# A change to a kernel

A Trainium2 kernel in raw Bass. Each change is traced through the code before it is run; then its result is given, and at the end why.

## The inputs

The reference program's inputs, by name, type and shape:

~~~text
L0_attn_x: float32 [8, 256, 128]
L0_attn_Wq: float32 [128, 128]
L0_attn_Wk: float32 [128, 128]
L0_attn_Wv: float32 [128, 128]
L0_attn_Wo: float32 [128, 128]
L0_attn_lq1: float32 [8]
L0_attn_lk1: float32 [8]
L0_attn_lq2: float32 [8]
L0_attn_lk2: float32 [8]
L0_ffn_Wr: float32 [128, 8]
L0_ffn_br: float32 [8]
L0_ffn_W1: float32 [8, 128, 512]
L0_ffn_b1: float32 [8, 512]
L0_ffn_g1: float32 [8, 512]
L0_ffn_be1: float32 [8, 512]
L0_ffn_W2: float32 [8, 512, 128]
L0_ffn_b2: float32 [8, 128]
L0_ffn_g2: float32 [8, 128]
L0_ffn_be2: float32 [8, 128]
~~~

## The kernel

This version passes the check below. Parts that the changes do not touch are left out, as marked.

~~~python
from contextlib import ExitStack
import math
import concourse.bass as bass
from concourse import mybir
F32 = mybir.dt.float32
BF16 = mybir.dt.bfloat16
I32 = mybir.dt.int32
U32 = mybir.dt.uint32
ALU = mybir.AluOpType
ACT = mybir.ActivationFunctionType
X = mybir.AxisListType.X
P = 128
BATCH, SEQ, DIM = 8, 256, 128
TOK = BATCH * SEQ
TT = TOK // P
NE, TOPK, FF = 8, 2, 512
FC = FF // P
SLOT_TILES = TOPK * TOK // P + NE - 1
PAIRS = (SLOT_TILES + 1) // 2
EPS = 1e-5
BIG = 3.0e38
HEADS, HD, SUB = 8, 8, 16
VD = DIM // HEADS
SLOTS, MAXSLOT = 8, 6
LAMBDA_INIT = 0.8 - 0.6 * math.exp(-0.3 * 6)
GUARD = 2.0 ** 60
A_STEPS, B_STEPS, D_STEPS = 8, 3, 5
PACK = 8
# ... lines 29 to 34 stand in the diff
TABLES = (0, 2 * AHEAD, SLOT_TILES)
def experts(eng, eid, n, count):
    v = eng.value_load(eid[0:1, bass.ds(n, 1)], min_val=0, max_val=NE ** PACK - 1)
    return [(v >> (3 * k)) & (NE - 1) for k in range(count)]
# ... lines 39 to 51 left out
        self.eng, self.sem, self.base, self.n = eng, sem, 0, 0
    def start(self, base, n=0):
        self.base, self.n = base, n
# ... lines 55 to 63 left out
    def start(self, base, n=0):
        pass
def build(nc, x, Wq, Wk, Wv, Wo, lq1, lk1, lq2, lk2, Wr, br, W1, b1, g1, be1, W2, b2, g2, be2, out, stages=("f1", "at", "f2")):
    with ExitStack() as ctx:
# ... lines 68 to 71 left out
        banks = ctx.enter_context(nc.psum_tensor("bank", [P, 8, 512], F32))
        bank = [banks[:, i, :] for i in range(8)]
        quad = banks[:, 3:7, :]
        xn_dram = nc.dram_tensor("xn_scratch", [TOK, DIM], F32).ap()
        y_dram = nc.dram_tensor("y_scratch", [YBASE + TOPK * TOK + 40 * P, DIM], F32).ap()
        xr_dram = nc.dram_tensor("xr_scratch", [NE * TOK + (NE - 1) * P, ROW], F32).ap()
        xs = sb("xs", [P, TT, DIM])
        row_buf = [sb(f"row_buf{i}", [P, HALF * TOPK * ROW]) for i in range(2)]
        xn = row_buf[0][:, 0:TT * DIM].rearrange("p (t d) -> p t d", d=DIM)
        w1s = sb("w1s", [P, NE * FF])
        early = sb("early", [P, HEADS * 2 * 3 * P])
# ... lines 83 to 99 left out
        gsum = sb("gsum", [P, TT * NE])
# ... lines 101 to 106 left out
        ident = sb("ident", [P, P])
# ... lines 108 to 111 left out
        before = sb("before", [P, P], BF16)
# ... lines 113 to 126 left out
        oh = sb("oh", [P, TOPK, TT, NE])
        m12 = sb("m12", [P, TOPK, TT])
        mw = sb("mw", [P, TT])
        picked = sb("picked", [P, TT, NE], BF16)
        gate = sb("gate", [P, TOPK, TT])
# ... lines 132 to 138 left out
        posf = sb("posf", [P, TOPK * TT])
        posi = sb("posi", [P, TOPK * TT], U32)
# ... lines 141 to 182 left out
        yo = sb("yo", [P, 2, 2, DIM])
        yk4 = sb("yk4", [P, 2 * YRING, TOPK, DIM])
        ysum = sb("ysum", [P, 2, DIM])
        s_ld_x = sem("s_ld_x")
        s_ld_w = sem("s_ld_w")
# ... lines 188 to 202 left out
        s_w2c = sem("s_w2c")
# ... lines 204 to 239 left out
        diag8 = early[:, 0:TT * P].rearrange("p (t k e) -> p t k e", k=TOPK, e=P)
        yk_last = early[:, TT * P:].rearrange("p (t k e) -> p t k e", k=TOPK, e=P)
        prob = early[:].rearrange("p (g s e) -> p g s e", g=HEADS, s=2)
# ... lines 243 to 247 left out
        orr = sb("orr", [P, 2 * HEADS])
        vnew = sb("vnew", [P, 2, DIM])
        oT = sb("oT", [P, 2 * P])
# ... lines 251 to 256 stand in the diff
                  "dest yld0 yld1 pcomb comb lstep gsum gTp gTc be2 be2a")
        sems = {k: {n: sem(f"{k}_{n}") for n in f"{names[k]} {common}".split()} for k in stages if k != "at"}
        block = ctx.enter_context(nc.Block())
# ... lines 260 to 262 left out
        EMPTIED = 16 + 16 * (NE + 1)
        def landed(b):
            return (b // 2 + b % 2) * ROWS
        def first_row(t, k):
            u = TOPK * t + k
            return sems["f1"][f"xg{u}"], 16 * len(range(u, SLOT_TILES, 4)) + 16
        def loads(b):
            ring = (sems["f2"]["yld0"], sems["f2"]["yld1"], sems["f1"]["dest"], s_ld_w2)
            return ring[b % 4], 16 * (b // 4 + 1) + (16 if b % 4 == 3 else 0)
        def moe_sync(sp, S, first):
            if first:
                sp.wait_ge(S["xn"], TT)
                sp.dma_start(xn_dram.rearrange("(p t) d -> p t d", p=P), xn).then_inc(S["xnst"], 16)
            if first:
# ... lines 277 to 283 stand in the diff
                return
            for d in range(BATCH - 2):
                second_copies(sp, S, d)
            for q in range(2):
                load_tiles(sp, S, q)
            sp.wait_ge(S["yst0"], 16 * PAIRS)
            sp.wait_ge(S["yst1"], 16 * (SLOT_TILES - PAIRS))
            rows_y = y_dram[YBASE:YBASE + TOPK * TOK, :].rearrange("(p a) d -> p a d", p=P)
# ... lines 292 to 299 left out
        def load_tiles(sp, S, q):
# ... lines 301 to 305 left out
            for n in range(a, b):
# ... lines 307 to 310 left out
                    sp.wait_ge(S["dest"], p - 1)
                sp.dma_start(xgw[:, n % 4, :], xr_dram[bass.ds(v, P), :]).then_inc(S[f"xg{n % 4}"], 16)
        SCATTERED_BY = (0, 10, TT)
# ... lines 314 to 321 stand in the diff
        def second_copies(sp, S, d):
            sp.wait_ge(S["xn"], 2 * d + 2)
            sp.wait_ge(sems["f1"]["xnst"], EMPTIED + 16 * d)
            r = rows_of[d // 4][:, 2 * (d % 4):2 * (d % 4) + 2, :, 0:DIM]
            sp.dma_start(r[:, :, 1, :], r[:, :, 0, :]).then_inc(sems["f1"]["xnst"], 16)
        def row_numbers(pool, half):
            return pool.iota(rows_of[half][:, :, :, DIM], pattern=[[TOPK, HALF], [1, TOPK]], base=YBASE + TOPK * HALF * half,
                             channel_multiplier=TOPK * TT, allow_small_or_imprecise_dtypes=True)
        def scatter(pool, S, t):
            pool.wait_ge(S["pos"], 2 * (t // 2) + 2)
            pool.wait_ge(S["xn"], t + 1)
            if t == 0:
                pool.wait_ge(sems["f1"]["xnst"], EMPTIED)
            if t == HALF:
                pool.wait_ge(S["base"], 6)
            for k in range(TOPK):
                if k and t < 12:
                    pool.wait_ge(sems["f1"]["xnst"], EMPTIED + 16 * (t // 2 + 1))
                c = k * TT + t
                pool.indirect_dma_start(out=xr_dram, out_offset=bass.IndirectOffsetOnAxis(ap=slot2[:, c:c + 1], axis=0),
                                        in_=rows_of[t // HALF][:, t % HALF, k, :], in_offset=None
                                        ).then_inc(scattered(sum(t >= n for n in SCATTERED_BY[1:]))[0], 16)
        def moe_gpsimd(pool, S, first):
            if not first:
                tiles = [range(min(2, SLOT_TILES - 2 * p)) for p in range(PAIRS)]
# ... lines 347 to 353 left out
                def outgoing(p):
                    pool.wait_ge(S["dest"], p + 1)
                    pool.wait_ge(S["yf"], p + 1)
                    for j in tiles[p]:
                        pool.indirect_dma_start(out=y_dram, out_offset=bass.IndirectOffsetOnAxis(ap=dest_u[:, 2 * p + j:2 * p + j + 1], axis=0),
                                                in_=yo[:, p % 2, j, :], in_offset=None).then_inc(S[f"yst{p % 2}"], 16)
# ... lines 360 to 372 left out
                for p in range(2, PAIRS):
                    outgoing(p)
                    if p + 4 < PAIRS:
# ... lines 376 to 380 left out
            pool.wait_ge(S["xnst"], 16)
            pool.wait_ge(S["slot"], 1)
            def gather(n, u):
                pool.indirect_dma_start(out=xg[:, u, :], out_offset=None, in_=xn_dram,
                                        in_offset=bass.IndirectOffsetOnAxis(ap=slot_u[:, n:n + 1], axis=0)
                                        ).then_inc(S[f"xg{u}"], 16)
            tiles = [range(min(2, SLOT_TILES - 2 * p)) for p in range(PAIRS)]
# ... lines 388 to 393 left out
            F = sems["f2"]
            pool.wait_ge(s_colc, 2 + NE)
            pool.memset(row_buf[1][:], 0.0).then_inc(F["base"], 1)
            pool.wait_ge(F["base"], 1)
            pool.memset(row_buf[1][:].rearrange("p (c w) -> p c w", w=ROW)[:, :, DIM], NOWHERE).then_inc(F["base"], 1)
            pool.iota(spare, pattern=[[P, 40]], base=YBASE + TOPK * TOK, channel_multiplier=1,
                      allow_small_or_imprecise_dtypes=True).then_inc(F["base"], 1)
            for p in range(PAIRS - 4):
                pool.wait_ge(S["xTp"], p + 3)
                for j in tiles[p + 4]:
# ... lines 404 to 412 stand in the diff
            st(pool.tensor_copy(parts[:, 0, :], brb[:]))
            st(pool.tensor_tensor(left, brb[:], parts[:, 0, :], ALU.subtract))
            st(pool.tensor_copy(parts[:, 1, :], left))
            st(pool.tensor_tensor(left, left, parts[:, 1, :], ALU.subtract))
            st(pool.tensor_copy(parts[:, 2, :], left))
            for j in range(3):
                st(pool.tensor_scalar(parts[:, j, :], parts[:, j, :], ident[:, j:j + 1], None, ALU.mult))
            st(pool.tensor_tensor(parts[:, 3, :], parts[:, 0, :], parts[:, 1, :], ALU.add))
            st(pool.tensor_tensor(parts[:, 3, :], parts[:, 3, :], parts[:, 2, :], ALU.add))
        def turned_rows(act, S, g, first):
            act.wait_ge(S["xnTp"], g + 1)
            if g == 3:
                act.wait_ge(S["lgp"], 1)
            act.copy(turned_slot(g), turn_bank(g)[:].rearrange("p (a b) -> p a b", a=4)).then_inc(S["xnTc"], 1)
# ... lines 427 to 433 left out
        def turned_batch(act, S, d):
            act.wait_ge(S["xnTp"], d + 1)
            if d >= 2:
                act.wait_ge(S["lgp"], d - 1)
            act.copy(xnT[:, d % 2, 0:2, :], routing_banks(d)[0].rearrange("p (a b) -> p a b", a=2)).then_inc(S["xnTc"], 1)
        def turn_batch(pe, S, d):
# ... lines 440 to 443 left out
            last.then_inc(S["xnTp"], 1)
        def batch_logits(pe, S, d):
            if d == 0:
                pe.wait_ge(s_mask, NMASK + NBIAS)
            pe.wait_ge(S["xnTc"], d + 1)
# ... lines 449 to 473 left out
        def batch_marks(dve, S, step, d):
# ... lines 475 to 481 left out
            dve.tensor_tensor(picks[:, d, 1:3, :], oh[:, 0, t2, :], oh[:, 1, t2, :], ALU.add).then_inc(S["picked"], 1)
# ... lines 483 to 520 left out
        def deviations(act, S, g, n=2):
# ... lines 522 to 524 left out
        def pair_banks(S):
            return (bank[0], (1, 3)) if S is sems["f1"] else (bank[2], (3, 3))
        def scalar_pair(act, S, first):
# ... lines 528 to 533 left out
            def relu(m, u, k=2):
# ... lines 535 to 538 left out
                act.activation(hh[:, u, 0:k, :], banks[:, h_at[u]:h_at[u] + k, :], ACT.Relu).then_inc(S["relu"], 1)
            def copy_hT(n, u, k=2):
# ... lines 541 to 543 left out
                act.copy(hT[:, u, 0:k, :], banks[:, 5:5 + k, :]).then_inc(S["hTc"], 1)
# ... lines 545 to 550 left out
            def finish(m, u, k=2):
# ... lines 552 to 556 left out
                last.then_inc(S["yf"], 1)
            return copy_xT, relu, copy_hT, sqrt1, sqrt2, finish
        def moe_scalar(act, S, first):
            if first:
                act.activation(spad, eps_c[:], ACT.Sqrt)
            if first:
                deviations(act, S, 0, 4)
                for g in range(1, 4):
                    deviations(act, S, g, 4)
                    turned_rows(act, S, g - 1, first)
                    if g == 1:
                        act.wait_ge(s_cols, 1)
                        act.copy(cols[:], bank[6][:, 0:96]).then_inc(s_colc, 1)
                        act.wait_ge(s_cols, 2)
                        act.copy(be2p[:], bank[7][:, 0:DIM]).then_inc(s_colc, 1)
# ... lines 572 to 591 left out
            def gates_turned():
                act.wait_ge(S["gTp"], 1)
                act.copy(gsT[:], gates_bank(first)).then_inc(S["gTc"], 1)
            if first:
                gates_turned()
            copy_xT, relu, copy_hT, sqrt1, sqrt2, finish = scalar_pair(act, S, first)
            def body(n, u, kx=2, kh=2, k=2, lag=True):
# ... lines 599 to 604 left out
                if kh:
                    relu(n + 1, 1 - u, kh)
                if lag:
                    finish(n - 1, 1 - u)
            if first:
                copy_xT(0, 0)
                own_rows(act, 1)
                def own_b2(h):
                    act.wait_ge(s_b2m, h + 1)
                    act.copy(b2p[:, 512 * h:512 * h + 512], bank[6 + h][:]).then_inc(s_mixed, 1)
                own_b2(0)
                relu(0, 0)
# ... lines 617 to 623 left out
            with act.Fori(1 if first else AHEAD // 2, PAIRS // 2 - 2) as i:
                for u in range(2):
                    body(i * 2 + u, u)
            left = [min(2, max(0, SLOT_TILES - 2 * p)) for p in range(PAIRS + 2)]
            for n in range(PAIRS - 4, PAIRS):
# ... lines 629 to 634 stand in the diff
                gate_diagonals(act, (4, 5, 12, 13))
        def turn_rows(pe, S, g, first):
            pe.wait_ge(S["xn"], 4 * g + 4)
            for j in range(4):
                last = pe.transpose(turn_bank(g)[:, j * P:(j + 1) * P], xn[:, 4 * g + j, :], ident[:])
            last.then_inc(S["xnTp"], 1)
        def logits(pe, S, g, first):
            pe.wait_ge(S["xnTc"], g + 1)
# ... lines 643 to 646 left out
        def tensor_pair(pe, S):
            x_at, h_at = pair_banks(S)
            def turn_x(m, i, u, k=2):
                if not (isinstance(m, int) and m == 0):
                    pe.wait_ge(S["xTc"], m)
                for j in range(k):
                    pe.wait_ge(S[f"xg{2 * u + j}"], i * 16 + 16)
                    last = pe.transpose(x_at[:, j * P:j * P + P], xg[:, 2 * u + j, :], ident[:])
                last.then_inc(S["xTp"], 1)
            def hidden(m, u, es):
                pe.wait_ge(S["xTc"], m + 1)
                if h_at[0] == h_at[1]:
                    if not (isinstance(m, int) and m == 0):
                        pe.wait_ge(S["relu"], m)
                elif not (isinstance(m, int) and m < 2):
                    pe.wait_ge(S["relu"], m - 1)
                for j, e in enumerate(es):
                    last = pe.matmul(bank[h_at[u] + j][:], xT[:, u, j, :], w1s[:, bass.ds(e * FF, FF)], start=True, stop=True)
                last.then_inc(S["h"], 1)
            def turn_h(n, u, k=2):
                pe.wait_ge(S["relu"], n + 1)
# ... lines 668 to 683 left out
        def moe_tensor(pe, S, first):
            def keep_warm(n, bk):
                for _ in range(n):
                    pe.matmul(bank[bk][:], ones16[:], iota_rep[:, 0:64, :].rearrange("p a b -> p (a b)"), start=True, stop=True)
            if first:
                turn_rows(pe, S, 0, first)
                pe.wait_ge(s_ld_w, 16 * 7)
                pe.wait_ge(s_const, N_REP)
                pe.transpose(bank[6][:, 0:96], rows, ident[0:96, 0:96]).then_inc(s_cols, 1)
# ... lines 693 to 706 left out
                for t in range(TT - 2, -1, -1):
                    w = TT - 1 - t
                    pe.matmul(bank[3][:, (t + 1) * NE:TT * NE].rearrange("p (a b) -> p a b", b=NE), ones16[:],
                              picked[:, t:t + 1, :].to_broadcast([P, w, NE]), start=False, stop=(t == 0),
                              skip_group_check=(t > 0))
# ... lines 712 to 716 left out
                for c in range(TOPK * TT):
                    if c % 16 == 0:
                        pe.wait_ge(S["oh"], c // 16 + 1)
# ... lines 720 to 725 left out
            def turn_gates():
                pe.wait_ge(S["gsum"], 1)
                pe.transpose(gates_bank(first), gsum[:], ident[:]).then_inc(S["gTp"], 1)
# ... lines 729 to 732 left out
            def body(n, i, u, e, kx=2, kh=2, k=2):
                turn_h(n, u, k)
                if kx:
# ... lines 736 to 742 stand in the diff
                pe.wait_ge(s_mixed, h + 1)
                pe.matmul(bank[3 + h][:], sel17[:, 0, :], wmix[:, 512 * h:512 * h + 512], start=True, stop=True).then_inc(s_wmix, 1)
                pe.matmul(bank[6 + h][:], sel17[:, 1, :], wmix[:, 512 * h:512 * h + 512], start=True, stop=True).then_inc(s_b2m, 1)
            if first:
# ... lines 747 to 758 left out
                pe.wait_ge(s_w2c, 2)
# ... lines 760 to 763 left out
            with pe.Fori(1 if first else AHEAD // 2, PAIRS // 2 - 2) as i:
# ... lines 765 to 767 left out
            left = [min(2, max(0, SLOT_TILES - 2 * p)) for p in range(PAIRS + 2)]
            e = experts(pe, eid, 2 * PAIRS - 8, 7)
            pe.wait_ge(s_be2x, 3)
            for n in range(PAIRS - 4, PAIRS):
                if n == PAIRS - 3 and not first:
                    turn_gates()
                if n == PAIRS - 1:
                    pe.wait_ge(S["gTc"], 1)
# ... lines 776 to 786 stand in the diff
            for t in range(a, b):
                dve.wait_ge(sems["f1"]["lstep"], (0 if S is sems["f1"] else TT + 4 * PAIRS) + t + 1)
                dve.bn_aggr(mv[:, t, :], stats[:, t, :]).then_inc(S["mv"], 1)
        def row_norm(dve, S, step, a, b, n):
# ... lines 791 to 793 left out
                dve.tensor_scalar(xn[:, t, :], xs[:, t, :], mv[:, t, 0:1], rstd[:, t:t + 1],
                                  ALU.subtract, ALU.mult).then_inc(S["xn"], 1)
        def moe_vector(dve, S, step, first):
            if first:
# ... lines 798 to 803 stand in the diff
                step(dve.tensor_scalar(neg_lam[:], neg_lam[:], -LAMBDA_INIT, None, ALU.add))
                center_weights(dve, step)
            expert_loop_vector(dve, S, step, first)
        def pack_experts(dve, S, step, a, b):
            a = max(a - PACK + 1, 0)
            n = b - a
            step(dve.tensor_scalar(eidf[:], eidf[:], float(NE - 1), None, ALU.min))
            two, four = ecmp[:, 0:6, :].rearrange("p a b -> p (a b)"), ecmp[:, 6:12, :].rearrange("p a b -> p (a b)")
            step(dve.scalar_tensor_tensor(two[:, 0:46], eidf[:, 1:47], float(NE), eidf[:, 0:46], ALU.mult, ALU.add))
            step(dve.scalar_tensor_tensor(four[:, 0:44], two[:, 2:46], float(NE ** 2), two[:, 0:44], ALU.mult, ALU.add))
            dve.scalar_tensor_tensor(eid[:, a:b], four[:, a + 4:b + 4], float(NE ** 4), four[:, a:b], ALU.mult, ALU.add).then_inc(S["eid"], 1)
        def tile_table(dve, S, step, q):
# ... lines 816 to 818 left out
            if q == 0:
                step(dve.memset(eidf[:], float(NE - 1)))
# ... lines 821 to 829 left out
            step(dve.tensor_tensor(ecmp[:, 0:n], tile_iota[0:1, 0:n, None].to_broadcast(shape), end[0:1, None, :].to_broadcast(shape), ALU.is_ge))
            step.begin(dve.tensor_reduce(eidf[:, a:b], ecmp[:, 0:n], X, ALU.add))
            gaps = (ecmp[:, 24:24 + n] if q == 0 else early[0:1, 0:n * NE].rearrange("p (a b) -> p a b", b=NE))
# ... lines 833 to 835 left out
            dve.scalar_tensor_tensor(addr[:, a:b], begun, float(P), first_at[:, 0:n], ALU.mult, ALU.add).then_inc(S["slot"], 1)
# ... lines 837 to 849 left out
        def gates(dve, S, step):
# ... lines 851 to 856 left out
            dve.tensor_tensor(gsum[:], gmix[:, 0].rearrange("p t a -> p (t a)"), gmix[:, 1].rearrange("p t a -> p (t a)"),
                              ALU.add).then_inc(S["gsum"], 1)
# ... lines 859 to 865 left out
        def first_routing(dve, S, step):
# ... lines 867 to 889 left out
            dve.tensor_tensor(picked[:], oh[:, 0], oh[:, 1], ALU.add).then_inc(S["picked"], 1)
            dve.tensor_tensor(mw[:], m12[:, 1, :], m12[:, 0, :], ALU.subtract).then_inc(S["top"], 1)
# ... lines 892 to 906 left out
            for q in range(2):
# ... lines 908 to 915 left out
                dve.tensor_scalar(oh_hi[:, 1, :, c], oh_hi[:, 1, :, c], row_id[:], None, ALU.mult).then_inc(S["oh"], 1)
# ... lines 917 to 929 left out
        def vector_pair(dve, S, steps):
            ls = steps(dve, S["lstep"])
            PER, BEFORE = 4, TT if S is sems["f1"] else 0
            def stats1(m, u, k=2):
                dve.wait_ge(S["relu"], m + 1)
# ... lines 935 to 965 left out
            def y_norm(m, u, es):
# ... lines 967 to 969 left out
                if not (isinstance(m, int) and m < 2):
                    dve.wait_ge(S["yf"], m - 1)
# ... lines 972 to 980 left out
        def expert_loop_vector(dve, S, step, first):
# ... lines 982 to 989 left out
            left = [min(2, max(0, SLOT_TILES - 2 * p)) for p in range(PAIRS + 2)]
# ... lines 991 to 995 left out
            with dve.Fori(1 if first else AHEAD // 2, PAIRS // 2 - 2) as i:
# ... lines 997 to 1001 left out
            e = experts(dve, eid, 2 * PAIRS - 10, 8)
            for n in range(PAIRS - 4, PAIRS):
                body(n, n % 2, e[2 * (n - PAIRS + 4):2 * (n - PAIRS + 4) + 2], k=left[n], kh=left[n + 1])
# ... lines 1005 to 1012 stand in the diff
                gate_diagonals(dve, (6, 7, 14, 15))
        PE_BATCHES = (2, 3, 6, 7)
        COMBINED = (4, 8, 13, 13, 12, 17, 18, 18)
# ... lines 1016 to 1020 left out
        def gate_diagonals(eng, tiles):
            eng.wait_ge(sems["f2"]["gsum"], 1)
            for t in tiles:
                for k in range(TOPK):
                    g = gate[:, k, t:t + 1]
                    if eng is nc.scalar:
                        last = eng.activation(diag8[:, diag_at(t), k, :], ident[:], ACT.Copy, scale=g)
                    else:
                        last = eng.tensor_scalar(diag8[:, diag_at(t), k, :], ident[:], g, None, ALU.mult)
            last.then_inc(s_diag, 1)
        def combine_tensor(pe, S):
            pe.wait_ge(s_diag, 2)
            for b in PE_BATCHES:
                pe.wait_ge(*loads(b))
                for t in (2 * b, 2 * b + 1):
                    for k in range(TOPK):
                        last = pe.matmul(bank[BE2_BANKS[t // 4]][:, (t % 4) * DIM:(t % 4 + 1) * DIM], diag8[:, diag_at(t), k, :], yk_last[:, t, k, :],
                                         start=False, stop=(k == TOPK - 1), skip_group_check=True)
                last.then_inc(S["pcomb"], 1)
        def combine_vector(dve, S):
            def weigh_rows(b, done):
                dve.wait_ge(*loads(b))
                for k in range(TOPK):
                    for t in (2 * b, 2 * b + 1):
                        if k:
                            dve.wait_ge(S["comb"], done + 1 + t % 2)
                        dve.scalar_tensor_tensor(xs[:, t, :], yk_last[:, t, k, :], gate[:, k, t:t + 1], xs[:, t, :], ALU.mult, ALU.add
                                                 ).then_inc(S["comb"], 1)
            def add_products(a, b, done):
                dve.wait_ge(S["pcomb"], done)
                x = xs[:, 2 * a:2 * b + 2, :]
                dve.tensor_tensor(x, x, bank[BE2_BANKS[a // 2]][:].rearrange("p (t d) -> p t d", d=DIM), ALU.add
# ... lines 1053 to 1063 left out
        def stages_of(t):
            return [not isinstance(t, int) or 0 <= t - k < BATCH for k in range(4)]
        def att_gpsimd(pool, S):
            def rows(b, ks):
                if ks[0] == 0 and b >= 3:
                    pool.wait_ge(S[f"yld{b % 2}"], landed(b) - ROWS)
                if ks[0] == 0 and b >= YRING:
                    pool.wait_ge(S["comb"], b - YRING + 1)
                if ks[0] == 1:
                    pool.wait_ge(S[f"yld{b % 2}"], landed(b) - ROWS // 2)
# ... lines 1074 to 1081 stand in the diff
                y = yk4[:, 2 * (b % YRING):2 * (b % YRING) + 2, :, :]
                pool.tensor_tensor(y, y, gate[:, :, 2 * b:2 * b + 2].rearrange("p k t -> p t k")[:, :, :, None].to_broadcast([P, 2, TOPK, DIM]),
                                   ALU.mult).then_inc(S["pcomb"], 1)
# ... lines 1085 to 1092 left out
            F = sems["f2"]
            def batch_norm(d):
# ... lines 1095 to 1097 left out
                pool.wait_ge(F["sd"], b - 1)
                pool.tensor_tensor(rstd[:, a:b], sdev[:, a:b], neg_half[:, 0:2], ALU.pow).then_inc(F["sd"], 1)
                pool.wait_ge(F["sd"], b)
# ... lines 1101 to 1108 stand in the diff
                if A_:
# ... lines 1110 to 1121 stand in the diff
                    rows(t + 2, (0,))
                for r in SCATTERED[0].get(t, ()):
                    scatter(pool, F, r)
# ... lines 1125 to 1145 left out
        def att_scalar(act):
# ... lines 1147 to 1150 left out
            act.copy(wqkvo[:, 1:3], bank[5][:, P:3 * P].rearrange("p (a b) -> p a b", a=2)).then_inc(A["wTc"], 1)
            F = sems["f2"]
            copy_xT, relu, copy_hT, sqrt1, sqrt2, finish = scalar_pair(act, F, False)
            def half_values(s, seq):
                act.wait_ge(A["o"], seq * 2 + s + 1)
                act.copy(oTs[:, s].rearrange("p a e -> p (a e)"), bank[s][:]).then_inc(A["oTv"], 1)
# ... lines 1157 to 1159 left out
            def outputs_turned(d, at=bank[7]):
                act.wait_ge(A["oTp"], d + 1)
                act.copy(oT[:], at[:, 0:2 * P]).then_inc(A["oTc"], 1)
            def turn(t, par):
# ... lines 1164 to 1179 left out
                if C_:
                    act.wait_ge(A["mTp"], c + 1)
                    act.copy(mxT[:], bank[7][:, 0:3 * P // 2].bitcast(BF16)).then_inc(A["mTc"], 1)
# ... lines 1183 to 1189 left out
                if A_:
                    act.wait_ge(A["xTp"], t + 1)
                    act.copy(axT[:], bank[7][:, 0:2 * P]).then_inc(A["xTc"], 1)
# ... lines 1193 to 1202 left out
                if B_:
                    act.wait_ge(A["vc"], t * 2)
                    act.copy(vaug[:, 1 - par, :, :, 0:VD], vnew[:].rearrange("p u (a e) -> p u a e", e=VD)).then_inc(A["vaug"], 1)
                if A_:
                    for u in range(2):
# ... lines 1208 to 1211 left out
                        act.copy(qk[:, :, u, :], o[:, 0:2 * DIM].rearrange("p (a b) -> p a b", a=2)).then_inc(A["qkv"], 1)
                        act.copy(vnew[:, u, :], o[:, 2 * DIM:3 * DIM]).then_inc(A["vc"], 1)
                def piece(j):
                    act.wait_ge(A["astep"], t * A_STEPS + 5 + 2 * j)
                    act.copy(part[:, j], qk.rearrange("p a u e -> p a (u e)")).then_inc(A["astep"], 1)
# ... lines 1217 to 1281 left out
        def mask_factors(pool):
            st = Steps(pool, s_mask)
            jcol, first, jback = mrow[:, 0:1], mrow[:, 1:2], mrow[:, 2:3]
            st(pool.tensor_scalar(first, row_id[:], 65.0, 64.0, ALU.is_ge, ALU.mult))
            st(pool.tensor_tensor(jcol, row_id[:], first, ALU.subtract))
            st(pool.tensor_scalar(jcol, jcol, 1.0, None, ALU.subtract))
            st(pool.tensor_scalar(first, jcol, 0.0, None, ALU.is_equal))
# ... lines 1289 to 1291 left out
            st(pool.tensor_scalar(mlhs[:, 0, :], io, jcol, None, ALU.is_equal))
            st(pool.tensor_scalar(mrhs[:, 0, :], io64, jcol, -BIG, ALU.is_gt, ALU.mult))
            st(pool.tensor_scalar(mlhs[:, 1, :], io, 63.0, None, ALU.subtract))
            st(pool.tensor_scalar(mlhs[:, 1, :], mlhs[:, 1, :], jcol, None, ALU.is_equal))
            st(pool.tensor_scalar(mlhs[:, 1, 0:64], mlhs[:, 1, 0:64], first, None, ALU.max))
            st(pool.tensor_scalar(mrhs[:, 1, :], io64, jcol, -BIG, ALU.is_ge, ALU.mult))
            st(pool.tensor_scalar(mlhs[:, 2, :], io, jback, None, ALU.is_equal))
# ... lines 1299 to 1301 left out
            st(pool.tensor_scalar(mlhs[:, 3, :], mlhs[:, 3, :], jcol, None, ALU.is_equal))
            st(pool.tensor_scalar(mrhs[:, 3, :], io64, jcol, -BIG, ALU.is_lt, ALU.mult))
        def att_tensor(pe):
            def keep_warm(n, bk=3):
                for _ in range(n):
                    pe.matmul(bank[bk][:], ones16[:], iota_rep[:, 0:64, :].rearrange("p a b -> p (a b)"), start=True, stop=True)
            F = sems["f2"]
            pe.wait_ge(sems["f1"]["ya"], PAIRS)
            pe.wait_ge(s_mask, NMASK)
            pe.wait_ge(s_ld_a, 80)
# ... lines 1312 to 1318 stand in the diff
                    last = pe.transpose(dst.bitcast(BF16)[:, hp * P:hp * P + P],
                                        src[:, u * SUB + 2 * hp:u * SUB + 2 * hp + 2].rearrange("p a s e -> p (a s e)"), ident16[:])
                return last
            def turn(t, par):
# ... lines 1323 to 1394 left out
                for g in range(1, HEADS + 1):
# ... lines 1396 to 1403 left out
                    if C_ and g == 4:
# ... lines 1405 to 1407 left out
                        if t >= 4:
                            pe.wait_ge(F["xnTc"], t - 3)
# ... lines 1410 to 1514 left out
        def att_vector(dve, step):
            a_step, b_step, d_step = (LoopSteps(dve, A[n]) for n in ("astep", "bstep", "dstep"))
            def early_combine(b):
                S = sems["f1"]
# ... lines 1519 to 1530 left out
            F = sems["f2"]
            dve.wait_ge(sems["f1"]["be2a"], 4)
            early_combine(0)
            def statistics(a):
                for u in range(2):
                    dve.bn_stats(ast[:, u, :], xs[:, bass.ds(a * 2 + u, 1), :]).then_inc(A["astep"], 1)
# ... lines 1537 to 1614 left out
            def residual(d, at=bank[7]):
                dve.wait_ge(A["res"], d + 1)
                x2 = xs[:, bass.ds(d * 2, 2), :]
                dve.tensor_tensor(x2, x2, at[:, 2 * P:4 * P].rearrange("p (a e) -> p a e", e=DIM), ALU.add).then_inc(A["x2"], 1)
            def turn(t, par):
# ... lines 1620 to 1624 left out
                if A_:
                    dve.wait_ge(sems["f1"]["comb"], t + 1)
# ... lines 1627 to 1738 left out
        def bias_parts(pool, st):
            pool.wait_ge(s_dve, 1)
            pool.wait_ge(s_ld_w, 16 * 7)
# ... lines 1742 to 1763 left out
        def center_weights(dve, step):
            dve.wait_ge(s_bc, 16)
            w2cv = w2c[:].rearrange("p (a c d) -> p a c d", a=NE, c=FC)
            for h in range(2):
# ... lines 1768 to 1773 left out
                last.then_inc(s_w2c, 1)
# ... lines 1775 to 1786 left out
        def _(sp):
            sp.dma_start(xs[:], x.rearrange("b (u p) d -> p (b u) d", p=P)).then_inc(s_ld_x, 16)
            sp.dma_start(wrs[:], Wr).then_inc(s_ld_w, 16)
            sp.dma_start(rows[0:32, :], g1.rearrange("a (c p) -> (a c) p", p=P)).then_inc(s_ld_w, 16)
            sp.dma_start(rows[32:64, :], be1.rearrange("a (c p) -> (a c) p", p=P)).then_inc(s_ld_w, 16)
            sp.dma_start(rows[64:96, :], b1.rearrange("a (c p) -> (a c) p", p=P)).then_inc(s_ld_w, 16)
            sp.dma_start(b1s, b1.rearrange("a (c p) -> (a c) p", p=P)).then_inc(s_ld_w, 16)
            sp.wait_ge(s_const, N_IDENT)
            sp.dma_start(wmix[16:17, :], b2.rearrange("(o a) d -> o (a d)", o=1)).then_inc(s_ld_w, 16)
            sp.dma_start(be2r[:], be2).then_inc(s_ld_w, 16)
# ... lines 1797 to 1800 left out
            for k in sems:
                moe_sync(sp, sems[k], k == list(sems)[0])
            sp.wait_ge(s_out, 16 * BATCH)
        @block.gpsimd
        def _(pool):
# ... lines 1806 to 1808 left out
            pool.affine_select(out=ident[:], in_=ones[:], compare_op=ALU.is_equal, fill=0.0, base=0,
                               pattern=[[-1, P]], channel_multiplier=1).then_inc(s_const, 1)
            pool.wait_ge(s_const, N_IDENT)
            pool.tensor_copy(rep8[:].rearrange("p (t a) -> p t a", a=NE), ident[0:NE, None, 0:NE].to_broadcast([NE, TT, NE])).then_inc(s_const, 1)
# ... lines 1813 to 1815 left out
            st(pool.affine_select(out=sel17[:, 0, :], in_=ones[:], compare_op=ALU.is_ge, fill=0.0, base=NE - 1,
                                  pattern=[[0, P]], channel_multiplier=-1))
            st(pool.tensor_scalar(sel17[:, 0, :], sel17[:, 0, :], 1.0 / FF, None, ALU.mult))
            st(pool.affine_select(out=sel17[:, 1, :], in_=ones[:], compare_op=ALU.is_ge, fill=0.0, base=16,
                                  pattern=[[0, P]], channel_multiplier=-1))
            pool.affine_select(out=sel17[:, 1, :], in_=sel17[:, 1, :], compare_op=ALU.is_ge, fill=0.0, base=-NE,
                               pattern=[[0, P]], channel_multiplier=1).then_inc(s_const, 1)
            pool.tensor_tensor(mask16[:], ident[0:16, 0:NE], ident[0:16, NE:2 * NE], ALU.add).then_inc(s_const, 1)
            pool.tensor_scalar(cmat, ident[:], float(P), -1.0, ALU.mult, ALU.add).then_inc(s_const, 1)
            st(pool.memset(ones16[:], 1.0))
            pool.affine_select(out=before[:], in_=ones16[:], compare_op=ALU.is_gt, fill=0.0, base=0,
                               pattern=[[1, P]], channel_multiplier=-1).then_inc(s_const, 1)
            st(pool.memset(e_lt[:], 1.0))
            pool.affine_select(out=e_lt[:], in_=e_lt[:], compare_op=ALU.is_gt, fill=0.0, base=0,
                               pattern=[[1, NE], [-1, NE]], channel_multiplier=0).then_inc(s_const, 1)
            io = dict(channel_multiplier=0, allow_small_or_imprecise_dtypes=True)
            pool.iota(first_w[:], pattern=[[-1, NE]], base=NE, **io).then_inc(s_const, 1)
            st(pool.iota(lo_iota[:], pattern=[[1, P]], base=0, **io))
            st(pool.iota(tcol[:], pattern=[[1, TOPK], [TOPK, TT]], base=0, **io))
            pool.iota(tile_iota[:], pattern=[[1, 48]], base=0, **io).then_inc(s_const, 1)
            pool.iota(row_id[:], pattern=[[0, 1]], base=1, channel_multiplier=1, allow_small_or_imprecise_dtypes=True).then_inc(s_const, 1)
            pool.tensor_copy(iota_rep[:], lo_iota[:, :, None].to_broadcast([P, P, 8])).then_inc(s_const, 1)
            pool.tensor_copy(tcol16[:], tcol[:]).then_inc(s_const, 1)
            pool.tensor_copy(ident16[:], ident[:]).then_inc(s_const, 1)
# ... lines 1840 to 1844 left out
            st(pool.affine_select(out=own_t[:], in_=ones[:, 0:TT], compare_op=ALU.is_ge, fill=0.0, base=0,
                                  pattern=[[-NE, TT]], channel_multiplier=1))
            pool.affine_select(out=own_t[:], in_=own_t[:], compare_op=ALU.is_ge, fill=0.0, base=NE - 1,
                               pattern=[[NE, TT]], channel_multiplier=-1).then_inc(s_const, 1)
            bias_parts(pool, st)
            pool.wait_ge(sems["f1"]["xn"], TT)
# ... lines 1851 to 1856 left out
            st(pool.affine_select(out=sel2[:], in_=sel2[:], compare_op=ALU.is_ge, fill=0.0, base=0,
                                  pattern=[[-64, 2], [-3, HEADS]], channel_multiplier=1))
            st(pool.affine_select(out=sel2[:], in_=sel2[:], compare_op=ALU.is_ge, fill=0.0, base=2,
                                  pattern=[[64, 2], [3, HEADS]], channel_multiplier=-1))
# ... lines 1861 to 1867 left out
            moe_gpsimd(pool, sems["f1"], True)
            att_gpsimd(pool, sems["f1"])
            moe_gpsimd(pool, sems["f2"], False)
        @block.scalar
        def _(act):
            act.wait_ge(s_const, N_EPS)
            for k in stages:
                att_scalar(act) if k == "at" else moe_scalar(act, sems[k], k == stages[0])
        @block.tensor
        def _(pe):
# ... lines 1878 to 1880 left out
            for n, k in enumerate(stages):
                att_tensor(pe) if k == "at" else moe_tensor(pe, sems[k], n == 0)
        @block.vector
        def _(dve):
            step = Steps(dve, s_dve)
            step(dve.memset(row_buf[1][:, 0:NE * FF // 2], 0.0))
            moe_vector(dve, sems["f1"], step, True)
            att_vector(dve, step)
            moe_vector(dve, sems["f2"], step, False)
            combine_vector(dve, sems["f2"])
# ... lines 1891 to 1909 left out
~~~

## The check

Each version is built for the chip and then run in the instruction-level simulator with its race detector on. The run must end, and the outputs must be finite and agree with the reference within bounds. A version can fail by a data race, a semaphore race, a deadlock, NaN or inf, wrong values, a read of memory that it has not written, or a refusal by the build. The simulator fills memory that was never written with NaN and refuses most reads of bytes that still belong to an earlier tile.

## Change 1, to the kernel above

~~~diff
--- before.py
+++ after.py
@@ -29,6 +29,8 @@
 YBASE = TOPK * TT
 YRING = 4
 ROW = DIM + 1
+LATE = PAIRS - 2
+LATE_TILES = SLOT_TILES - 2 * LATE
 HALF = TT // 2
 NOWHERE = 16384.0
 AHEAD = 6
@@ -251,6 +253,10 @@
         a_names = ("wT wTc lam lame var rs xn xTp xTc proj qkv vc kcopy kTp kTc qTp qTc s smax mparts mTp mTc "
                    "st prob o oTv ot ow msq rms onorm oTp oTc res x2 vaug astep bstep dstep").split()
         A = {n: sem(f"at_{n}") for n in a_names}
+        late_oh = early[:, 0:2 * TOPK * LATE_TILES * P].rearrange("p (k t n e) -> p k t n e", k=TOPK, t=2, n=LATE_TILES)
+        late_oT = early[:, 1536:1536 + 2 * LATE_TILES * P].rearrange("p (t n e) -> p t n e", t=2, n=LATE_TILES)
+        late_slot = early[:, 2304:2304 + LATE_TILES * P]
+        first_at_row = early[:, 2696:2696 + TOPK * 2].bitcast(U32)
         names = {"f1": "xnst oh slotp", "f2": "base pos sc"}
         common = ("mv sd xn xnTp xnTc lgp top gexp picked rankp slot eid "
                   "xg0 xg1 xg2 xg3 xTp xTc h relu bn mv1 sq1 hTp hTc A ya mv2 sq2 yz yf yst0 yst1 "
@@ -277,7 +283,7 @@
                 for p in range(PAIRS):
                     k = min(2, SLOT_TILES - 2 * p)
                     sp.wait_ge(S["yf"], p + 1)
-                    sp.dma_start(y_dram[2 * p * P:(2 * p + k) * P, :].rearrange("(j p) d -> p j d", p=P), yo[:, p % 2, 0:k, :]
+                    sp.dma_start(y_dram[late_row(p):late_row(p) + k * P, :].rearrange("(j p) d -> p j d", p=P), yo[:, p % 2, 0:k, :]
                                  ).then_inc(S[f"yst{p % 2}"], 16)
                     if p % 2 == 1 and p // 2 <= NE:
                         empty_rows(sp, sems["f2"], p // 2)
@@ -314,8 +320,12 @@
         def scattered(q):
             semaphore, rows_before = (first_row(0, 0), (sems["f2"]["sc"], 0))[q]
             return semaphore, rows_before + 16 * TOPK * (SCATTERED_BY[q + 1] - SCATTERED_BY[q])
+        def late_row(p):
+            return (2 * p + (1 if p >= LATE else 0)) * P
         def empty_rows(sp, S, e):
             sp.wait_ge(S["base"], 2)
+            if e == 0:
+                sp.dma_start(y_dram[2 * LATE * P:(2 * LATE + 1) * P, :], row_buf[1][:, 0:DIM]).then_inc(s_ld_w, 16)
             n = TT if e < NE else NE - 1
             sp.dma_start(xr_dram[e * TOK:e * TOK + n * P, :].rearrange("(p c) w -> p (c w)", p=P), row_buf[1][:, 0:n * ROW]
                          ).then_inc(sems["f1"]["xnst"], 16)
@@ -404,9 +414,22 @@
                     gather(2 * p + 8 + j, 2 * (p % 2) + j)
             row_numbers(pool, 0).then_inc(F["base"], 1)
             pool.tensor_scalar(picks[:, 0, 0, :], lo_iota[:, 0:NE], float(TT), None, ALU.mult).then_inc(F["base"], 1)
+            late_rows(pool, S)
             bias_rows(pool)
-            pool.wait_ge(S["xnst"], EMPTIED)
-            row_numbers(pool, 1).then_inc(F["base"], 1)
+        def late_rows(pool, S):
+            pool.wait_ge(S["gsum"], 1)
+            pool.wait_ge(s_w2c, 2)
+            at = posf[:].rearrange("p (k t) -> p k t", k=TOPK)[:, :, 0:2]
+            pool.iota(late_slot, pattern=[[1, LATE_TILES * P]], base=2 * LATE * P, channel_multiplier=0,
+                      allow_small_or_imprecise_dtypes=True).then_inc(S["oh"], 1)
+            pool.tensor_scalar(first_at_row.rearrange("p (k t) -> p k t", k=TOPK), at, float(2 * LATE * P), None, ALU.min).then_inc(S["oh"], 1)
+            pool.wait_ge(S["oh"], 4)
+            for t in range(2):
+                for k in range(TOPK):
+                    c = k * TT + t
+                    last = pool.tensor_scalar(late_oh[:, k, t].rearrange("p n e -> p (n e)"), late_slot, posf[:, c:c + 1], gate[:, k, t:t + 1],
+                                              ALU.is_equal, ALU.mult)
+                last.then_inc(S["oh"], 1)
         def bias_rows(pool):
             st = Steps(pool, s_mask, NMASK)
             left, parts = lg[:, 0, :], picked
@@ -629,6 +652,10 @@
                 body(n, n % 2, kx=left[n + 2], kh=left[n + 1], k=left[n])
                 if n == PAIRS - 3 and not first:
                     gates_turned()
+                if n >= LATE and first:
+                    act.wait_ge(S["xnTp"], n - LATE + 5)
+                    act.copy(late_oT[:, n - LATE].rearrange("p n e -> p (n e)"), bank[LATE_BANKS[n - LATE]][:, 0:LATE_TILES * P]
+                             ).then_inc(S["xnTc"], 1)
             sqrt2(PAIRS - 1, (PAIRS - 1) % 2, left[PAIRS - 1])
             finish(PAIRS - 1, (PAIRS - 1) % 2, left[PAIRS - 1])
             if not first:
@@ -736,7 +763,17 @@
                     turn_x(n + 2, i + 1, u, kx)
                 if kh:
                     hidden(n + 1, 1 - u, e[2:2 + kh])
+                if first and isinstance(n, int) and n >= LATE:
+                    late_turned(n - LATE)
                 second(n, u, e[0:k])
+            def late_turned(t):
+                pe.wait_ge(S["oh"], 5 + t)
+                pe.wait_ge(S["relu"], PAIRS - 1)
+                for n in range(LATE_TILES):
+                    for k in range(TOPK):
+                        last = pe.matmul(bank[LATE_BANKS[t]][:, n * P:(n + 1) * P], late_oh[:, k, t, n, :], ident[:], start=(k == 0),
+                                         stop=(k == TOPK - 1))
+                last.then_inc(S["xnTp"], 1)
             def shared_bias(q):
                 pe.matmul(bank[BE2_BANKS[q]][:], gsT[:], be2x[:, 4 * q:4 * q + 4, :], start=True, stop=True).then_inc(S["be2"], 1)
             def own_products(h):
@@ -776,11 +813,26 @@
                     shared_bias(0)
                 body(n, n // 2, n % 2, e[2 * (n - PAIRS + 4):], kx=left[n + 2], kh=left[n + 1], k=left[n])
             for q in range(1, 4):
+                if first and q > 1:
+                    pe.wait_ge(S["xnTc"], 3 + q)
                 shared_bias(q)
-            if not first:
+            if first:
+                late_products(pe, LATE)
+            else:
                 keep_warm(35, 6)
                 combine_tensor(pe, S)
         BE2_BANKS = (0, 1, 2, 4)
+        LATE_BANKS = (2, 4)
+        def late_products(pe, p):
+            S = sems["f1"]
+            pe.wait_ge(S["yf"], p + 1)
+            pe.wait_ge(S["xnTc"], 6)
+            for j in range(min(2, SLOT_TILES - 2 * p)):
+                for t in range(2):
+                    last = pe.matmul(bank[BE2_BANKS[0]][:, t * DIM:(t + 1) * DIM], late_oT[:, t, 2 * (p - LATE) + j, :], yo[:, p % 2, j, :],
+                                     start=False, stop=(p == PAIRS - 1), skip_group_check=True)
+            if p == PAIRS - 1:
+                last.then_inc(S["be2"], 1)
         def row_stats(dve, S, a, b):
             for t in range(a, b):
                 dve.bn_stats(stats[:, t, :], xs[:, t, :]).then_inc(sems["f1"]["lstep"], 1)
@@ -798,6 +850,9 @@
                 dve.wait_ge(s_ld_x, 16)
             if first:
                 first_routing(dve, S, step)
+                late_places = m12[:].rearrange("p k t -> p (k t)")
+                step(dve.tensor_scalar(late_places, posf[:], float(2 * LATE * P), float(P), ALU.is_ge, ALU.mult))
+                step(dve.tensor_tensor(posi[:], posf[:], late_places, ALU.add))
                 gates(dve, S, step)
                 dve.wait_ge(A["lame"], 1)
                 step(dve.tensor_tensor(neg_lam[:], lam_e[:, 1:2], lam_e[:, 0:1], ALU.subtract))
@@ -1005,8 +1060,8 @@
             e = experts(dve, eid, SLOT_TILES - 1, 1)
             y_part(PAIRS - 1, (PAIRS - 1) % 2, e)
             y_norm(PAIRS - 1, (PAIRS - 1) % 2, e)
-            for q in range(4) if first else (0, 2):
-                dve.wait_ge(S["be2"], q + 1)
+            for q in (1, 2, 3, 0) if first else (0, 2):
+                dve.wait_ge(S["be2"], 5 if first and q == 0 else q + 1)
                 x4 = xs[:, 4 * q:4 * q + 4, :]
                 dve.tensor_tensor(x4, x4, bank[BE2_BANKS[q]][:].rearrange("p (t d) -> p t d", t=4), ALU.add).then_inc(S["be2a"], 1)
             if not first:
@@ -1074,8 +1129,12 @@
                 for k in ks:
                     for t in (2 * b, 2 * b + 1):
                         c = k * TT + t
-                        pool.indirect_dma_start(out=yk4[:, t % (2 * YRING), k, :], out_offset=None, in_=y_dram[0:SLOT_TILES * P, :],
-                                                in_offset=bass.IndirectOffsetOnAxis(ap=posi[:, c:c + 1], axis=0)
+                        if b == 0:
+                            done, at = y_dram[0:(2 * LATE + 1) * P, :], first_at_row[:, 2 * k + t:2 * k + t + 1]
+                        else:
+                            done, at = y_dram[0:(SLOT_TILES + 1) * P, :], posi[:, c:c + 1]
+                        pool.indirect_dma_start(out=yk4[:, t % (2 * YRING), k, :], out_offset=None, in_=done,
+                                                in_offset=bass.IndirectOffsetOnAxis(ap=at, axis=0)
                                                 ).then_inc(first_row(t, k)[0] if b == 0 else S[f"yld{b % 2}"], 16)
             def combine(b):
                 hold_pool(S[f"yld{b % 2}"], landed(b))
@@ -1101,8 +1160,10 @@
                 for t in range(a, b):
                     pool.tensor_scalar(rows_of[t // HALF][:, t % HALF, 0, 0:DIM], xs[:, t, :], mv[:, t, 0:1], rstd[:, t:t + 1],
                                        ALU.subtract, ALU.mult).then_inc(F["xn"], 1)
-            pool.wait_ge(S["yst0"], 8 * PAIRS)
-            pool.wait_ge(S["yst1"], 8 * PAIRS)
+            pool.wait_ge(S["oh"], 4)
+            pool.wait_ge(s_ld_w, 16 * 8)
+            pool.wait_ge(S["yst0"], 8 * LATE)
+            pool.wait_ge(S["yst1"], 8 * LATE)
             rows(0, (0, 1))
             for t in range(BATCH + 3):
                 A_, B_, C_, D_ = stages_of(t)
@@ -1110,12 +1171,16 @@
                     pool.wait_ge(A["var"], t + 1)
                     pool.tensor_tensor(ars[:], ave[:], neg_half[:, 0:2], ALU.pow).then_inc(A["rs"], 1)
                 if t == 0:
+                    pool.wait_ge(S["yst0"], 8 * PAIRS)
+                    pool.wait_ge(S["yst1"], 8 * PAIRS)
                     rows(1, (0,))
                     rows(1, (1,))
                     pool.wait_ge(S["yld1"], landed(1))
                     rows(2, (0,))
                 if t == 1:
                     rows(2, (1,))
+                    pool.wait_ge(S["xnst"], EMPTIED)
+                    row_numbers(pool, 1).then_inc(F["base"], 1)
                 if 4 <= t <= BATCH + 1:
                     batch_norm(t - 4)
                 if 2 <= t < 4:
@@ -1312,7 +1377,8 @@
             for j in range(4):
                 last = pe.transpose(bank[5][:, j * P:(j + 1) * P], wrow[:, j, :], ident[:])
             last.then_inc(A["wT"], 1)
-            keep_warm(59)
+            late_products(pe, PAIRS - 1)
+            keep_warm(26)
             pe.wait_ge(A["wTc"], 1)
             def turn8(src, u, dst):
                 for hp in range(HEADS):
~~~

### Trace

1. Hunks in order.
 - Constants: `PAIRS = 20`, so `LATE = 18`; `SLOT_TILES = 39`, so `LATE_TILES = 3`.
 - Views in `early` (6144 floats): `late_oh` 0:1536, `late_oT` 1536:2304, `late_slot` 2304:2688, `first_at_row` 2696:2700.
 - `moe_sync` stores through `late_row(p)`; `empty_rows` adds a zero tile to `y_dram`, counted on `s_ld_w`.
 - Pool: `late_rows` on `oh`; `row_numbers(pool, 1)` leaves here.
 - Scalar: copies to `late_oT`, on `xnTp`/`xnTc`.
 - Tensor: `late_turned` in banks 2 and 4; `shared_bias` waits; `late_products` into bank 0, on `be2`.
 - Vector: `late_places` in `m12`, `posi` rewritten; `be2` order (1, 2, 3, 0).
 - Attention, pool: `rows(0)` uses `first_at_row` and lower `yst` waits; `row_numbers` moves to `t == 1`.
 - Attention, tensor: `late_products(pe, PAIRS - 1)`, fewer warm matmuls.

2. DRAM layout. Pairs 0 to 17 fill tiles 0 to 35. `late_row(18)` is 37*128 for two tiles; `late_row(19)` is 39*128 for one, ending at 40*128. Tile 36 is the zero tile. `rows(0)` reads `[0:37*P]`, which excludes every late store; `rows(1)` and later read `[0:40*P]`. `posi` adds 128 when `posf >= 4608`, which agrees, and `first_at_row = min(posf, 4608)` sends late rows to tile 36.

3. Is the zero tile really zero, and landed? `sp.wait_ge(S["base"], 2)` follows both memsets of `row_buf[1]`. Only column 128 of each 129-wide row holds `NOWHERE`, and the source is columns 0:128. Seven loads on `s_ld_w` are printed, matching the waits on `16 * 7`; this is the eighth, and pool waits on `16 * 8`. Could the new increment satisfy an earlier 112 wait? It is issued after `yf >= 2`, which needs tensor work beyond tensor's own 112 wait, and after `base`, which pool raises beyond its own. It cannot.

4. Can `yst0 >= 8 * LATE = 144` pass on partial counts? The Trainium skill's DMA page warns that two DMAs in flight on one semaphore can fill each other's count. Pairs 0, 2, ..., 16 are nine stores, 144. Pair 18's store needs `yf >= 19`, from `finish(18)`, which overwrites `yo[:, 0]`, the source of pair 16's store. The lines of `finish` that wait are left out; reuse of that buffer in the base version already requires pair 16's store to be complete there. No printed line puts the two stores in flight together. The later wait, 160 on each, is ten stores, the total.

5. `oh`. Vector gives 1 and 2; tensor waits on 1 and 2. Pool first waits on `gsum`, issued by vector after `first_routing`, so its two increments make 3 and 4 only afterwards. Pool's wait on 4 therefore covers `late_slot` and `first_at_row`. The two `late_oh` groups give 5 and 6, matching `5 + t`. Both `k` writes precede the increment on the same pool cores, each core working in order. The two pointer scalars are both fp32, and all operands are in SBUF, so pool may execute them.

6. Bytes of `early`. Vector's `gaps` scratch `early[0:1, 0:n * NE]` is used in `tile_table`, in the second feed-forward's routing, long after pool's `late_rows`. Pool also waits `s_w2c, 2`. Other aliases in the left-out lines cannot be examined. The later owner, `prob`, depends on attention, which needs `comb >= 1`; that needs the `rows(0)` gathers and `be2a` 4, hence `be2` 5, hence the last `late_oT` read. `first_at_row`'s gathers have also landed by then.

7. Mathematics. `late_oh` is [token, slot], gate where slot equals `posf`. Matmul with `ident` gives [slot, token] summed over `k`. `late_products` uses it as `lhsT` with `yo` [slot, D], giving [token, D]. Pair 18 uses n = 0, 1; pair 19 uses n = 2, j = 0 only. Only tokens of t = 0, 1 are covered, exactly those which `b == 0` gathers. No contribution is counted twice.

8. Banks 2 and 4. At n = 18, `hidden(19, 1)` has `kh = 1` and writes bank 3 only. `late_turned(0)` waits `relu >= 19`, which covers `relu(18)` reading banks 1:3 and `relu(17)` reading 3:5. At n = 19, bank 4 is free. Each n starts its own group with `start=(k == 0)`; clearing bits of the bank touches only finished groups and leaves their data. Output is 384 columns, within 512.
 `xnTp` goes 4 → 5, 6, and scalar waits on 5 and 6; `xnTc` goes 4 → 5, 6. `shared_bias(2)` waits on 5, `shared_bias(3)` on 6, so scalar's reads end before those banks are rewritten.

9. Bank 0. It is f1's `x_at`, but `left[20] = left[21] = 0`, so the last `turn_x` is at n = 17. `shared_bias(0)` writes all 512 columns with start, before `body(19)`. Nothing restarts the bank afterwards in the printed lines, so `start=False` adds to set bits. Vector reads it at `be2 >= 5`, raised only by the last matmul of pair 19; values 2, 3, 4 belong to q = 1, 2, 3. Vector never reads bank 0 while tensor writes it.

10. Does vector's wait on 5 close a cycle? It is raised in `att_tensor` after waits on `ya` (vector has done all 20), `s_mask >= NMASK` (finished before `bias_rows`), `s_ld_a`, then `yf >= 20` from scalar's `finish(19)`, which follows `y_norm(19)` on vector. Vector issues that before its wait. Pool's `late_rows` needs `xTp` up to 18, raised at body 15, before tensor needs `oh` 5. At n = 18 scalar's `relu(19)` and `finish(17)` precede its copy, and tensor's `hidden(19)` precedes `late_turned(0)`. No cycle appears.

11. Moved `row_numbers(pool, 1)`. It keeps its `EMPTIED` wait, still makes `base` 6, and runs at t = 1. Second copies need `batch_norm(0)` at t = 4, so nothing else can fill `xnst` first. `scatter` at t == HALF waits for `base` 6. The zero tile's source lacks column 128, and was awaited anyway.

12. `posi` and `m12`. Both operations use `step`, and vector finishes them before `gsum`, which pool awaited. `mw` has already been taken from `m12`; the body of `gates` is left out. Padding rows of `yo` meet zero weights, and they are computed from rows fetched by the ordinary gathers.

13. The riskiest access is the early gather from `y_dram` while pairs 18 and 19 are still being stored. The bound `y_dram[0:(2 * LATE + 1) * P, :]` and the `s_ld_w` and `yst` waits close it. No printed line yields a fault; the residue is unseen aliases of `early` and unseen waits. A pass is expected.

Verdict before the run: it passes the check (chance of passing: 80 in 100).

### Result

The version passed the check.

## Why change 1 passed

A near version failed with a data race:

~~~text
PsumBankConflict: PSUM bank conflict (core 0): Activation READ(bank) and the earlier PE WRITE(bank) both use PSUM bank 2, partitions 0-31, and nothing orders them: the earlier instruction is PE instruction #574 and engine Activation is only synchronized with PE instructions through #568.
Prior Instruction I-3711 :  PE Matmult wait:S[f1_xnTc]>=5 out=[dt.float32@bank_set+1024:[[4096, 128], [1, 512]]] in=[dt.float32@be2x_set+1024:[[2048, 128], [1, 512]], dt.float32@gsT_set:[[128, 128], [1, 128]]] start_tensor_calc=True stop_tensor_calc=True tile_size=(128, 128) tile_position=(0, 0)  update:S[f1_be2]++1
[cut]
~~~

From that version to this one:

~~~diff
--- before.py
+++ after.py
@@ -823,5 +823,5 @@
                 combine_tensor(pe, S)
         BE2_BANKS = (0, 1, 2, 4)
-        LATE_BANKS = (4, 2)
+        LATE_BANKS = (2, 4)
         def late_products(pe, p):
             S = sems["f1"]
~~~

It could most easily have broken where the added matmuls borrow banks 2 and 4 and `shared_bias` then takes them back. `late_turned(0)` and `late_turned(1)` write `bank[LATE_BANKS[t]]`. Scalar copies them out in that order, raising `xnTc` to 5, then 6. The tensor queue then issues `shared_bias(2)` after `pe.wait_ge(S["xnTc"], 3 + q)`, that is 5, into `BE2_BANKS[2]`, bank 2; `shared_bias(3)` waits for 6 and writes bank 4.

With `LATE_BANKS = (2, 4)`, value 5 means bank 2 has been read and 6 means bank 4 has, so each wait covers its own bank. The code decides this pairing.

The near version had `(4, 2)`: value 5 then meant only bank 4, and the second copy, still to read bank 2, was unordered with the write. The message shows this: a PE Matmult with `wait:S[f1_xnTc]>=5`, reading `be2x_set` and `gsT_set`, updating `f1_be2`, is the earlier write; an Activation READ of bank 2 conflicts. That read is likely the second `late_oT` copy, synchronized with PE only through #568, before #574. On a chip the PSUM page gives `PSUM_COLLISION` for such overlap, and the overwrite could replace the turned matrix before it is copied (not run).

The trace in hindsight. The forecast was right. Step 8 decided it: "`shared_bias(2)` waits on 5, `shared_bias(3)` on 6" is the ordering that the near version lost, though the step does not spell out that the order of `LATE_BANKS` must match that of `BE2_BANKS`. Step 13 ranks the early gather as riskiest; the near run broke at the banks instead.

Recounted: 39 tiles, 20 pairs, row 4608, nine stores making 144, `be2` 5, `base` 6, all as stated.

Step 4 rested on left-out lines of `finish`, steps 6 and 12 on unseen aliases and the body of `gates`. The pass settles them for this run in the simulator only.

To carry over. When a change borrows PSUM banks and a counting semaphore releases them, write down which bank each count frees, and check that the write waiting on that count targets that same bank, since swapping a bank list reverses the pairing silently.
